# A change to a kernel

A Trainium2 kernel in Tile for eight cores. Each change is traced through the code before it is run; then its result is given, and at the end why.

## The inputs

From the reference program:

~~~python
kernel_name = 'mk_seq_preln_d1_jaxref_r8_300691'
~~~

The reference program's inputs, by name, type and shape, before any split over the cores:

~~~text
L0_attn_x: bfloat16 [16, 256, 128]
L0_attn_W_qkv: bfloat16 [128, 384]
L0_attn_ln_gamma: bfloat16 [8]
L0_attn_ln_beta: bfloat16 [8]
L0_attn_W_proj: bfloat16 [128, 128]
L0_attn_b_proj: bfloat16 [128]
L0_ffn_Wqkv: bfloat16 [6, 128, 3072]
L0_ffn_q_scale: bfloat16 [6, 64]
L0_ffn_k_scale: bfloat16 [6, 64]
L0_ffn_Wo: bfloat16 [6, 1024, 128]
L0_ffn_ln_g: bfloat16 [6, 128]
L0_ffn_ln_b: bfloat16 [6, 128]
L0_ffn_W1: bfloat16 [6, 128, 682]
L0_ffn_b1: bfloat16 [6, 682]
L0_ffn_W2: bfloat16 [6, 341, 128]
L0_ffn_b2: bfloat16 [6, 128]
~~~

## The kernel

This version passes the check below. Parts that the changes do not touch are left out, as marked.

~~~python
import re
from contextlib import nullcontext
import numpy as np
import concourse.tile as tile
from concourse import mybir
BF = mybir.dt.bfloat16
F32 = mybir.dt.float32
A = mybir.AluOpType
F = mybir.ActivationFunctionType
LNEXP = "natural_log_exp_and_others"
GELU = "gelu_and_others"
DEPTH = 6
BIAS = 5.829
POOLQ = (3,)
STICK = 1.895
OFF = {
    "ACT:V": -1.54,
    "ACT:Vm": -6.22,
    "ACT:ct": 1.24,
    "ACT:dlg2": -1.58,
    "ACT:ge": 4.75,
    "ACT:lk": 2.06,
    "ACT:lnlg": -5.63,
    "ACT:lnsq": -1.32,
    "ACT:lq": 19.21,
    "ACT:o0l0": -8.06,
    "ACT:o0l1": -1.36,
    "ACT:o0r0": 0.36,
    "ACT:o0r1": 0.09,
    "ACT:q0l1": -7.97,
    "ACT:q0r0": 4.73,
    "ACT:q0r1": -2.06,
    "ACT:q0s1": -0.26,
    "ACT:rawk": 1.57,
    "ACT:rb0": -1.06,
    "ACT:rb1": 2.40,
    "ACT:rec1": -5.50,
    "ACT:rk": -2.15,
    "ACT:rq": 4.35,
    "ACT:vec": 7.26,
    "DVE:O0n": 1.36,
    "DVE:On": 10.84,
    "DVE:W0c": -6.19,
    "DVE:b1e": 0.71,
    "DVE:cen": -7.97,
    "DVE:hh": 11.29,
    "DVE:inv": -6.91,
    "DVE:kr": -3.83,
    "DVE:mine": 9.39,
    "DVE:ones": 2.89,
    "DVE:q0f": 4.18,
    "DVE:q0n0": -8.60,
    "DVE:q0n1": 17.81,
    "DVE:qsbc": -7.61,
    "DVE:qv": 8.28,
    "DVE:rCk": 8.24,
    "DVE:rawk": 2.63,
    "DVE:rawq": -19.84,
    "DVE:s": 4.03,
    "DVE:selb": -11.73,
    "DVE:selr": 1.11,
    "DVE:t": 8.95,
    "DVE:vTb": 1.55,
    "DVE:x1": 1.06,
    "DVE:x1b": -1.12,
    "DVE:xT": -1.16,
    "DVE:xa": 2.20,
    "DVE:xb": 15.10,
    "DVE:xf": 3.95,
    "DVE:xo": -4.96,
    "PE:O0n|Wp": -13.62,
    "PE:P|Vm": 2.10,
    "PE:W0c|z": -1.17,
    "PE:Ws|xs": -0.45,
    "PE:Wv|xs": 1.49,
    "PE:W|vTb": -8.22,
    "PE:W|xn": 2.83,
    "PE:W|z": 9.44,
    "PE:cen|x1b": 1.98,
    "PE:ct|q0s0": -3.55,
    "PE:ct|q0s1": -3.36,
    "PE:ct|vec": -3.94,
    "PE:ct|xin": -1.93,
    "PE:ct|xo": 4.65,
    "PE:k0m|q0f": 2.77,
    "PE:rec0|selr": 2.81,
    "PE:rk|selb": 4.06,
    "PE:rq|selb": -0.38,
    "PE:sqq|wsel": -0.75,
    "POOL:On": -4.58,
    "POOL:Vm": -8.24,
    "POOL:Ws": -6.03,
    "POOL:hh": -2.97,
    "POOL:qr": -1.06,
    "POOL:qsb": 5.20,
    "POOL:rawq": 21.16,
    "POOL:sqq": 1.81,
    "POOL:v": -2.06,
    "POOL:xf": 0.31,
    "SP:W": -0.08,
    "SP:Wo": 0.41,
    "SP:Wp": -11.33,
    "SP:Wv": -18.27,
    "SP:ct": 6.35,
    "SP:kbd": 8.80,
}
PSUM = {"ev": 2, "so": 3, "ho": 1, "tr": 2}
T = 256
DI = 341
CH = ((0, 128), (128, 128), (256, 85))
def input_shard_spec():
    return {"L0_attn_x": (("core_a", "core_b", "hbm"), None, None)}
def _tables():
    half = np.arange(0, 64, 2, dtype=np.float64)
    inv_freq = 1.0 / 10000.0 ** (half / 64)
    t = np.arange(T, dtype=np.float64)
    ang = inv_freq[:, None] * t[None, :]
    base = (half + 0.4 * 64) / (1.4 * 64)
    power = (t - T // 2) / 16
    sc = base[:, None] ** power[None, :]
    c = np.cos(ang)
    tn = np.sin(ang) / c
    perm = np.arange(T).reshape(2, 4, 32).transpose(0, 2, 1).reshape(-1)
    ctab = np.stack([c * sc, (c / sc)[:, perm]], 1) * 1024.0
    ctab = np.tile(ctab, (4, 1, 1)).reshape(128, 2 * T)
    tk = tn[:, perm]
    ttab = np.tile(np.stack([tn, -tn, tk, -tk], 1), (4, 1, 1)).reshape(128, 4 * T)
# ... lines 128 to 137 left out
    onesc = np.stack([np.tile(((np.arange(32) // 8) == cc) * 1.0, (128, 1)) for cc in range(4)], 1).reshape(128, 128)
    parts = dict(ident=ident, hm=hm, bd8=bd8, onesc=onesc, oneh=oneh, mask=mask, ctab=ctab, ttab=ttab)
    off, o = {}, 0
    for k, v in parts.items():
        off[k] = (o, v.shape[1])
        o += v.shape[1]
    return np.concatenate([np.asarray(v, np.float32) for v in parts.values()], 1), off
def _npbf(x):
    import ml_dtypes
    return x.astype(ml_dtypes.bfloat16)
LN_FUNCS = (F.Ln, F.Exp)
BW = {"SP": 0.05, "ACT": 0.05, "POOL": 0.5}
def _side(t):
    out, cur = [], None
    for tok in t.replace("(", " ( ").replace(")", " ) ").split():
        if tok == "(":
            cur = []
        elif tok == ")":
            out.append(cur)
            cur = None
        elif cur is not None:
            cur.append(tok)
        else:
            out.append([tok])
    return out
def _rearrange(arr, pat, **sizes):
    lhs, rhs = (_side(t) for t in pat.split("->"))
    dims = []
    for grp, n in zip(lhs, arr.shape):
        known = 1
        for x in grp:
            known *= sizes.get(x, 1)
        for x in grp:
            if x not in sizes:
                sizes[x] = n // known
        dims += grp
    arr = arr.reshape([sizes[x] for x in dims])
    order = [x for grp in rhs for x in grp]
    arr = arr.transpose([dims.index(x) for x in order])
    return arr.reshape([int(np.prod([sizes[x] for x in grp])) for grp in rhs])
class View:
    def __init__(self, tile_, arr, ops):
        self.tile, self.arr, self.ops = tile_, arr, ops
    @property
    def shape(self):
        return self.arr.shape
    def __getitem__(self, i):
        return View(self.tile, self.arr[i], self.ops + [lambda v: v[i]])
    def rearrange(self, p, **k):
        return View(self.tile, _rearrange(self.arr, p, **k), self.ops + [lambda v: v.rearrange(p, **k)])
    def unsqueeze(self, i):
        return View(self.tile, np.expand_dims(self.arr, i), self.ops + [lambda v: v.unsqueeze(i)])
    def broadcast_to(self, sh):
        return View(self.tile, np.broadcast_to(self.arr, sh), self.ops + [lambda v: v.broadcast_to(sh)])
    def bitcast(self, dt):
        return View(self.tile, self.arr[:, ::2], self.ops + [lambda v: v.bitcast(dt)])
    def real(self):
        v = self.tile.get()
        for f in self.ops:
            v = f(v)
        return v
class Lazy:
    def __init__(self, make, shape, dtype, name):
        self.make, self.shape, self.dtype, self.name, self.t = make, list(shape), dtype, name, None
        self.arr = np.arange(int(np.prod(shape)), dtype=np.int32).reshape(self.shape)
        self.row = int(np.prod(self.shape[1:]))
    def __getitem__(self, i):
        return View(self, self.arr[i], [lambda v: v[i]])
    def get(self):
        if self.t is None:
            self.t = self.make()
        return self.t
class Op:
    __slots__ = ("eng", "fn", "dur", "preds", "succs", "npred", "ready", "prio", "start", "end", "tab", "mark", "bias",
                 "alloc", "mode", "pos", "outn", "strm", "lab", "dma", "idx", "tiles")
class Rec:
    def __init__(self, nc):
        self.nc = nc
        self.ops, self.acc = [], {}
        self.psum, self.rot, self.tag_of = {}, {}, {}
        self.mark, self.bias = None, 0.0
        for name, eng in (("vector", "DVE"), ("scalar", "ACT"), ("tensor", "PE"), ("gpsimd", "POOL"), ("sync", "SP")):
            setattr(self, name, Eng(self, eng, getattr(nc, name)))
    def tile(self, t, tag, bufs, psum):
        name = t.name
        if psum:
            self.psum[name] = tag
        else:
            self.rot.setdefault((tag, bufs), []).append(name)
    @staticmethod
    def region(v):
        a = v.arr
        f = a[0] % v.tile.row
        return v.tile.name, int(a.flat[0]) // v.tile.row, int(a[-1].flat[0]) // v.tile.row + 1, int(f.min()), int(f.max()) + 1
    def add(self, eng, obj, m, a, k):
        aps = [x for x in list(a) + list(k.values()) if isinstance(x, View)]
        out = k["out"] if "out" in k else a[0]
        op = Op()
        op.outn = out.tile.name
        op.idx, op.eng, op.mark, op.bias = len(self.ops), eng, self.mark, self.bias
        self.mark = None
        real = lambda x: x.real() if isinstance(x, View) else x
        op.fn = lambda: getattr(obj, m)(*[real(x) for x in a], **{n: real(x) for n, x in k.items()})
        op.preds, op.succs, op.tiles = {}, [], set()
        op.tab = op.alloc = op.mode = op.dma = None
        strip = lambda t: re.sub(r"_\d+_\d+$|\d+$", "", t)
        if eng == "PE":
            use = sorted(x.tile.name for x in aps if x.tile.name not in self.psum)
            op.lab = f"PE:{strip(use[0])}|{strip(use[-1])}"
        else:
            op.lab = f"{eng}:{strip(out.tile.name)}"
        free = int(np.prod(out.shape[1:]))
        isps = lambda x: x.tile.name in self.psum
        anyps = any(isps(x) for x in aps)
        if m == "dma_start":
            op.dur = BW[eng]
            n = int(np.prod(out.shape)) * 2
            op.dma = n / 180e3 if "kbd" in out.tile.name else n / 330e3
        elif eng == "PE":
            kk, mm = a[1].shape[0], a[1].shape[-1]
            q = lambda v: 32 if v <= 32 else 64 if v <= 64 else 128
            op.mode = (q(kk), q(mm))
            op.dur = free / 2400 + 0.003
            r0, c0 = self.region(a[1])[1] // 32, self.region(out)[1] // 32
            op.pos = [(r0 + i) * 4 + c0 + j for i in range(op.mode[0] // 32) for j in range(op.mode[1] // 32)]
        elif eng == "ACT":
            op.dur = (0.051 if isps(a[1]) else 0.092) + free / 1200
            if any(isinstance(k.get(x), View) for x in ("bias", "scale")):
                op.dur += 0.093
            f = a[2]
            op.tab = "G" if f == F.Gelu else "L" if f in LN_FUNCS else None
        elif eng == "DVE":
            bf = all(x.tile.dtype == BF for x in aps) and not anyps
            sp = 1.0
            if bf and m == "tensor_tensor":
                sp = 2.0
            elif bf and m in ("tensor_copy", "tensor_scalar", "memset"):
                sp = 4.0
            elif m == "reciprocal":
                sp = 0.125
            op.dur = 0.065 + free / 960 / sp
        else:
            op.dur = 0.03 + free / 1200 if m == "memset" else 0.09 + 2 * free / 1000
        for x in aps:
            wr = x is out
            name, p0, p1, f0, f1 = self.region(x)
            op.tiles.add(name)
            lst = self.acc.setdefault(name, [])
            for (q0, q1, g0, g1, o, w) in lst:
                if (wr or w) and o is not op and p0 < q1 and q0 < p1 and (
                        (f0 < g1 and g0 < f1) or (wr and w and name in self.psum)):
                    self.edge(o, op, raw=w)
            lst.append((p0, p1, f0, f1, op, wr))
            if name in self.psum and len(lst) == 1:
                op.alloc = name
            elif name in self.psum and lst[0][4] is not op:
                self.edge(lst[0][4], op, raw=False)
        self.ops.append(op)
        return op
    def edge(self, a, b, raw=True):
        if a.dma is not None:
            lat = ("d", 0)
        elif a.eng == b.eng:
            lat = 0.0 if a.eng == "PE" or not raw else 0.13
        else:
            lat = 0.18
        cur = b.preds.get(a.idx)
        if cur is None or (isinstance(cur, float) and (isinstance(lat, tuple) or lat > cur)):
            b.preds[a.idx] = lat
    def schedule(self):
        ops = self.ops
        for (tag, bufs), names in self.rot.items():
            for i in range(bufs, len(names)):
                prev = self.acc.get(names[i - bufs], [])
                nxt = self.acc.get(names[i], [])
                if not nxt:
                    continue
                for x in prev:
                    for y in nxt:
                        if x[4] is not y[4] and (y[5] or y is nxt[0]):
                            self.edge(x[4], y[4], raw=False)
        for o, nx in zip(ops, ops[1:]):
            o.succs = []
            if o.mark == "mask":
                for p, lat in nx.preds.items():
                    if p != o.idx:
                        o.preds.setdefault(p, lat)
        ops[-1].succs = []
        for o in ops:
            o.npred = len(o.preds)
            for p, lat in o.preds.items():
                ops[p].succs.append((o, lat))
        full = lambda o, lat: (2.3 + o.dma) if isinstance(lat, tuple) else lat
        indeg = [o.npred for o in ops]
        order = [o for o in ops if o.npred == 0]
        for o in order:
            for s2, _ in o.succs:
                indeg[s2.idx] -= 1
                if indeg[s2.idx] == 0:
                    order.append(s2)
        assert len(order) == len(ops)
        for o in reversed(order):
            o.prio = o.dur + max([full(o, lat) + s2.prio for s2, lat in o.succs], default=0.0)
        for o in ops:
            o.prio += o.bias + OFF.get(o.lab, 0.0)
            o.ready = 0.0
        left = {}
        for o in ops:
            for t in o.tiles:
                if t in self.psum:
                    left[t] = left.get(t, 0) + 1
        slots = {tag: [0.0] * n for tag, n in PSUM.items()}
        tend = {}
        avail = {e: [] for e in ("DVE", "ACT", "PE", "POOL", "SP")}
        free = {e: 0.0 for e in avail}
        for o in ops:
            if o.npred == 0:
                avail[o.eng].append(o)
        rem = [o.npred for o in ops]
        table, gleft, dmafree = "L", 0, 1.0
        lastmode = None
        posfree = [0.0] * 16
        out = []
        n = 0
        INF = 1e18
        while n < len(ops):
            best = None
            for e, lst in avail.items():
                t_e, cand = INF, None
                for o in lst:
                    r = o.ready
                    if o.alloc is not None:
                        sl = slots[self.psum[o.alloc]]
                        r = max(r, min(sl)) if sl else INF
                    if o.tab is not None and table == "G" and o.tab == "L":
                        r = INF
                    if table == "G" and o.alloc is not None and o.mark != "pf" and self.psum[o.alloc] == "so":
                        r = INF
                    if o.tab == "G" and table == "L":
                        r = max(r, free[e]) + 1.28
                    r = max(r, free[e])
                    if r < t_e - 0.03 or (cand is not None and r < t_e + 0.03 and o.prio > cand.prio):
                        t_e, cand = min(r, t_e) if cand is not None and r >= t_e else r, o
                if cand is not None and (best is None or t_e < best[0]):
                    best = (t_e, e)
            assert best is not None and best[0] < INF, "no runnable op"
            t_e, e = best
            cand, cr = None, 0
            for o in avail[e]:
                r = o.ready
                if o.alloc is not None:
                    sl = slots[self.psum[o.alloc]]
                    r = max(r, min(sl)) if sl else INF
                if o.tab == "L" and table == "G":
                    r = INF
                if table == "G" and o.alloc is not None and o.mark != "pf" and self.psum[o.alloc] == "so":
                    r = INF
                pr = o.prio + (STICK if e == "PE" and o.mode == lastmode else 0.0)
                if r <= t_e + 0.03 and (cand is None or pr > cp):
                    cand, cr, cp = o, r, pr
            if cand is None:
                for o in avail[e]:
                    if o.tab == "G" and table == "L":
                        cand, cr = o, o.ready
            o = cand
            avail[e].remove(o)
            start = max(free[e], cr)
            if o.tab == "G" and table == "L":
                out.append((start, len(out), "G"))
                start = max(start, free[e]) + 1.28
                table, gleft = "G", 3
            if e == "PE":
                if lastmode is not None and lastmode != o.mode:
                    start = max([start] + posfree) + 0.1
                lastmode = o.mode
                start = max([start] + [posfree[i] for i in o.pos])
                for i in o.pos:
                    posfree[i] = start + o.dur
            o.start, o.end = start, start + o.dur
            out.append((start, len(out), o))
            if o.tab == "G":
                gleft -= 1
                if gleft == 0:
                    out.append((o.end, len(out), "L"))
                    table = "L"
                    o_end2 = o.end + 1.28
                else:
                    o_end2 = o.end
            elif o.mark == "pregelu" and slots["so"]:
                out.append((o.end, len(out), "G"))
                table, gleft = "G", 3
                o_end2 = o.end + 1.28
            else:
                o_end2 = o.end
            if e == "PE":
                o_end2 = start + 0.026
            free[e] = o_end2
            n += 1
            done = o.end
            if o.dma is not None:
                st = max(o.end + 1.3, dmafree)
                dmafree = st + o.dma
                done = dmafree + 0.9
            if o.alloc is not None:
                sl = slots[self.psum[o.alloc]]
                sl.remove(min(sl))
            for t in o.tiles:
                if t in self.psum:
                    left[t] -= 1
                    tend[t] = max(tend.get(t, 0.0), done)
                    if left[t] == 0:
                        slots[self.psum[t]].append(tend[t] + 0.18)
            for s2, lat in o.succs:
                s2.ready = max(s2.ready, done + (0.0 if isinstance(lat, tuple) else lat))
                rem[s2.idx] -= 1
                if rem[s2.idx] == 0:
                    avail[s2.eng].append(s2)
        out.sort(key=lambda x: (x[0], x[1]))
        return [x[2] for x in out], max(o.end for o in ops)
    def emit(self, tc):
        order, est = self.schedule()
        self.est = est
        with tc.manual_schedule():
            self.nc.scalar.preload_act_table_set(LNEXP)
            for o in order:
                if o == "G":
                    self.nc.scalar.preload_act_table_set(GELU)
                elif o == "L":
                    self.nc.scalar.preload_act_table_set(LNEXP)
                else:
                    o.fn()
class Eng:
    def __init__(self, rec, eng, obj):
        self._r, self._e, self._o = rec, eng, obj
    def __getattr__(self, m):
        return lambda *a, **k: self._r.add(self._e, self._o, m, a, k)
class K:
    def __init__(self, tc, ins, outs):
        self.tc, self.ins, self.outs = tc, ins, outs
        self.nc = Rec(tc.nc)
    def ps(self, tag="tr", shape=(128, 512), dt=F32):
        self.n = getattr(self, "n", 0) + 1
        nm = f"ps{self.n}"
        t = Lazy(lambda: self.pp.tile(list(shape), dt, name=nm, tag=tag, bufs=PSUM[tag]), shape, dt, nm)
        self.nc.tile(t, tag, PSUM[tag], True)
        return t
    SHARE = dict(q0l0="fa", q0l1="fa", q0r0="fb", q0r1="fb", lnlg="fa", lnrs="fb", lk="fa", lq="fa", dlg="fa",
                 o0l0="fa", o0l1="fa", o0r0="fb", o0r1="fb", lnsq="ba", q0s0="ba", q0s1="ba", q0n0="bb", q0n1="bb",
                 xb="bc", z="bd", x1b="bc", q0f="bd2", xn="bc", O0n="bd", xo="bc", xn0="fb",
                 P="sqk", rb0="sqq", rb1="kr")
    TWO = ("fa", "fb", "ba", "bb", "bc", "xs", "xf", "v", "dlg2")
    def w(self, b, name, shape, dt=BF):
        self.n = getattr(self, "n", 0) + 1
        tag = self.SHARE.get(name, name)
        bufs = 2 if tag in self.TWO else 1
        sh, nm = [128] + list(shape), f"{name}_{b}_{self.n}"
        t = Lazy(lambda: self.wp.tile(sh, dt, name=nm, tag=f"{tag}_{b}", bufs=bufs), sh, dt, nm)
        self.nc.tile(t, f"{tag}_{b}", bufs, False)
        return t
    def lt(self, shape, dt, name, tag, bufs=2):
        t = Lazy(lambda: self.lp.tile(list(shape), dt, name=name, tag=tag, bufs=bufs), shape, dt, name)
        self.nc.tile(t, "lp" + tag, bufs, False)
        return t
    def tile(self, shape, dt, name):
        return Lazy(lambda: self.cp.tile(list(shape), dt, name=name), shape, dt, name)
    def hp(self, n=0):
        return nullcontext()
    def setup(self):
        nc, ins = self.nc, self.ins
# ... lines 507 to 511 left out
        self.xin = self.tile([128, 4, 128], BF, name="xin")
        vec0 = self.tile([32, 128], BF, name="vec0")
        vec = self.tile([96, 128], BF, name="vec")
        nc.vector.memset(vec0[:], 0.0)
        nc.vector.memset(vec[:], 0.0)
        nc.sync.dma_start(out=self.xin[:], in_=x[:, :, :].rearrange("b (t p) c -> p (b t) c", p=128))
        ct = self.tile([128, tab.shape[1]], BF, name="ct")
        a0 = off["oneh"][0]
        nc.scalar.dma_start(out=ct[:, 0:a0], in_=dt[:, 0:a0])
        self.W0 = self.tile([128, 384], BF, name="W0")
        nc.sync.dma_start(out=self.W0[:], in_=ins["L0_attn_W_qkv"][:, :])
# ... lines 523 to 526 left out
        self.Wp0 = self.tile([128, 128], BF, name="Wp0")
        nc.sync.dma_start(out=self.Wp0[:], in_=ins["L0_attn_W_proj"][:, :])
        self.c = {k: ct[:, o : o + n] for k, (o, n) in off.items()}
        self.tabs = (ct, dt, a0)
        self.vi = {}
        r = 0
        def put(name, n, src, cols=(0, 128)):
            nonlocal r
            self.vi[name] = r
            g.dma_start(out=vec[r : r + n, cols[0] : cols[1]], in_=src)
            r += n
        self.vi["qs"] = r
        for qk, key in enumerate(("L0_ffn_q_scale", "L0_ffn_k_scale")):
            g.dma_start(out=vec[r : r + 12, :].rearrange("a (q p) -> a q p", q=4),
                        in_=ins[key][:, :].rearrange("l (h p) -> (l h) p", h=2).unsqueeze(1).broadcast_to((12, 4, 32)))
            r += 12
        qsb = self.tile([128, 2, 6, 64], BF, name="qsb")
        for qk, key in enumerate(("L0_ffn_q_scale", "L0_ffn_k_scale")):
            g.dma_start(out=qsb[:, qk], in_=ins[key][:, :].unsqueeze(0).broadcast_to((128, 6, 64)))
        put("lng", 6, ins["L0_ffn_ln_g"][:, :])
        put("lnb", 6, ins["L0_ffn_ln_b"][:, :])
        for ag in range(2):
            for c, (o, n) in enumerate(CH):
                put(f"b1_{ag}{c}", 6, ins["L0_ffn_b1"][:, ag * DI + o : ag * DI + o + n], (0, n))
        self.vec, self.nv, self.qraw, self.vec0 = vec, r, qsb, vec0
        cen = self.tile([128, 128], BF, name="cen")
        ones = self.tile([128, 128], BF, name="ones")
        nc.vector.memset(ones[:], 1.0 / 128)
        nc.vector.tensor_scalar(cen[:], self.c["ident"], 1.0 / 128, None, A.subtract)
        self.c["cen"], self.c["ones"], self.c["seld"] = cen[:], ones[:], self.c["oneh"]
        W0c = self.tile([128, 2, 16, 8], BF, name="W0c")
        self.W0c = W0c
        src = self.W0[:, 0:256].rearrange("p (h d) -> p h d", d=8)
        s0 = self.tile([128, 32], F32, name="s0")
        nc.vector.tensor_reduce(s0[:], src, axis=mybir.AxisListType.X, op=A.add)
        nc.vector.tensor_scalar(s0[:], s0[:], 0.125, None, A.mult)
        nc.vector.tensor_tensor(W0c[:].rearrange("p a h d -> p (a h) d"), src,
                                s0[:].unsqueeze(2).broadcast_to((128, 32, 8)), A.subtract)
        self.hmf = self.tile([128, 4], F32, name="hmf")
        nc.vector.tensor_copy(self.hmf[:], self.c["hm"])
        self.kbd, self.Vm, self.On, self.hh, self.acc = [], [], [], [], []
        for b in range(2):
            vm = self.tile([128, 2, 4, 128], BF, name=f"Vm{b}")
            g.memset(vm[:].rearrange("p a b c -> p (a b c)").bitcast(F32), 0.0)
            self.Vm.append(vm)
        for b in range(2):
            kb = self.tile([128, 4, 2, 2, 4, 128], BF, name=f"kbd{b}")
            g.memset(kb[:].rearrange("p a b c d e -> p (a b c d e)").bitcast(F32), 0.0)
            self.kbd.append(kb)
            on = self.tile([128, 4, 2, 258], BF, name=f"On{b}")
            g.memset(on[:, :, :, ::257], 0.0)
            self.On.append(on)
            hh = self.tile([128, 3, 258], BF, name=f"hh{b}")
            g.memset(hh[:, :, ::257], 0.0)
            g.memset(hh[64:96, 2, 1:257], 1.0)
            self.hh.append(hh)
        self.L = {}
    def setup1(self):
        nc, cp = self.nc, self.cp
        pv = self.ps()
        nc.tensor.matmul(pv[:, 0:32], self.vec0[:], self.c["ident"][0:32, 0:32], start=True, stop=True)
        self.v0 = self.tile([128, 4], F32, name="v0")
        nc.vector.tensor_copy(self.v0[:], pv[:, 0:4])
    def setup2(self):
        nc, cp = self.nc, self.cp
        nv = self.nv
        ct, dt, a0 = self.tabs
        nc.sync.dma_start(out=ct[:, a0:], in_=dt[:, a0:])
        pv = self.ps()
        nc.tensor.matmul(pv[:, 0:nv], self.vec[0:nv, :], self.c["ident"][0:nv, 0:nv], start=True, stop=True)
        self.vT = self.tile([128, nv], F32, name="vT")
        nc.vector.tensor_copy(self.vT[:], pv[:, 0:nv])
        self.vTb = self.tile([128, nv], BF, name="vTb")
        nc.vector.tensor_copy(self.vTb[:], pv[:, 0:nv])
        selb = self.tile([128, 4, 4, 32], BF, name="selb")
        selr = self.tile([128, 4, 2, 2, 64], BF, name="selr")
        idv = self.c["ident"].rearrange("p (j c x) -> p c j x", c=2, j=2)
        nc.vector.tensor_copy(selb[:], self.c["ident"].rearrange("p (g x) -> p g x", g=4)[:, :, 0:4].unsqueeze(3)
                              .broadcast_to((128, 4, 4, 32)))
        for j in range(2):
            nc.vector.tensor_copy(selr[:, :, j], idv[:, :, j, 0:4].rearrange("p c r -> p r c").unsqueeze(3)
                                  .broadcast_to((128, 4, 2, 64)))
        self.c["selb"] = selb[:].rearrange("p a b c -> p (a b c)")
        self.c["selr"] = selr[:].rearrange("p a b c d -> p (a b c d)")
    def setup3(self):
        nc, cp = self.nc, self.cp
        q0 = self.vi["qs"]
        qv = self.tile([128, 24], F32, name="qv")
        t1 = self.tile([128, 24], F32, name="t1")
        nc.vector.tensor_tensor(t1[:], self.vT[:, q0 : q0 + 24], self.vT[:, q0 : q0 + 24], A.mult)
        nc.vector.tensor_scalar(t1[:], t1[:], 1e-24, 2e-12, A.is_lt, A.mult)
        nc.vector.tensor_tensor(qv[:], self.vT[:, q0 : q0 + 24], t1[:], A.add)
        nc.vector.scalar_tensor_tensor(qv[:], qv[:], 2.0**-20, qv[:], A.mult, A.mult)
        inv = self.tile([128, 24], F32, name="inv")
        nc.vector.reciprocal(inv[:], qv[:])
        self.wsel = self.tile([128, 24, 32], BF, name="wsel")
        nc.vector.tensor_tensor(self.wsel[:], self.c["oneh"].unsqueeze(1).broadcast_to((128, 24, 32)),
                                inv[:].unsqueeze(2).broadcast_to((128, 24, 32)), A.mult)
        t2 = self.tile([128, 768], F32, name="t2")
# ... lines 626 to 628 left out
        self.qsb = self.tile([128, 2, 6, 2, 32], BF, name="qsbc")
        nc.vector.tensor_tensor(self.qsb[:].rearrange("p a b c d -> p (a b c d)"), qf, t2[:], A.add)
    def load_layer(self, l):
        nc, ins = self.nc, self.ins
        n = lambda s: f"{s}{l}"
        W = self.lt([128, 2048], BF, n("W"), "W", 1)
# ... lines 635 to 650 left out
    def prep_layer(self, l):
        nc = self.nc
        n = lambda s: f"{s}{l}"
        L = self.L[l]
        W, W1 = L["W"], L["W1"]
        Ws = self.lt([128, 2, 4, 2, 4, 32], BF, n("Ws"), "Ws")
        for qk in (1, 0):
            for h in range(2):
                nc.gpsimd.tensor_tensor(
                    Ws[:, qk, :, h],
                    W[:, qk * 1024 : qk * 1024 + 1024].rearrange("p (g r h d) -> p g r h d", g=4, r=4, h=2)[:, :, :, h],
                    self.qsb[:, qk, l, h].unsqueeze(1).unsqueeze(1).broadcast_to((128, 4, 4, 32)), A.mult)
        b1 = self.lt([128, 6], F32, n("b1e"), "b1e")
        pb = self.ps()
        for ag in range(2):
            for c, (o, k) in enumerate(CH):
                nc.tensor.matmul(pb[0:k, ag * 3 + c : ag * 3 + c + 1], W1[:, ag * DI + o : ag * DI + o + k],
                                 self.vTb[:, self.vi["lnb"] + l : self.vi["lnb"] + l + 1], start=True, stop=True)
        vi = self.vi["b1_00"] + l
        bv = b1[:].rearrange("p (a c) -> p a c", a=2)
        pbv = pb[:, 0:6].rearrange("p (a c) -> p a c", a=2)
        vv = self.vT[:, vi : vi + 31 : 6].rearrange("p (a c) -> p a c", a=2)
        nc.vector.tensor_tensor(bv[:, :, 0:2], pbv[:, :, 0:2], vv[:, :, 0:2], A.add)
        nc.vector.tensor_tensor(bv[0:85, :, 2], pbv[0:85, :, 2], vv[0:85, :, 2], A.add)
        L["Ws"], L["b1"] = Ws, b1
    def act(self, out, in_, f, **kw):
        return self.nc.scalar.activation(out, in_, f, **kw)
    def ln(self, b, xb, out, g=None):
        nc = self.nc
        xc = self.ps("ho")
        nc.tensor.matmul(xc[:, 0:T], self.c["cen"], xb, start=True, stop=True)
        sq = self.w(b, "lnsq", [T])
        self.act(sq[:], xc[:, 0:T], F.Square)
        va = self.ps()
        nc.tensor.matmul(va[:, 0:T], self.c["ones"], sq[:], start=True, stop=True)
        lg = self.w(b, "lnlg", [T], F32)
        self.act(lg[:], va[:, 0:T], F.Ln, bias=1e-5)
        rs = self.w(b, "lnrs", [T], F32)
        if g is not None:
            nc.mark = "pregelu"
        self.act(rs[:], lg[:], F.Exp, scale=-0.5)
        if g is None:
            out(xc[:, 0:T], rs[:])
        else:
            nc.vector.scalar_tensor_tensor(out, xc[:, 0:T], g, rs[:], A.mult, A.mult)
    def attn0(self, b):
        nc, c = self.nc, self.c
        px = self.ps(dt=BF, shape=(128, 1024))
        for t in range(2):
            nc.tensor.transpose(px[:, 128 * t : 128 * t + 128], self.xin[:, 2 * b + t, :], c["ident"])
        xT = self.w(b, "xT", [T], F32)
        nc.vector.tensor_copy(xT[:], px[:, 0:T])
        xb = self.w(b, "xb", [T])
        nc.vector.tensor_copy(xb[:], px[:, 0:T])
        z = self.w(b, "z", [T])
        self.ln(b, xb[:], lambda xc, rs: nc.vector.tensor_tensor(z[:], xc, rs, A.mult))
        yield
        gam = self.v0[:, 0:1]
        bet = self.v0[:, 1:2]
        qn = []
        for qk in range(2):
            pq = self.ps("so")
            nc.tensor.matmul(pq[:, 0:T], self.W0c[:, qk].rearrange("p h d -> p (h d)"), z[:], start=True, stop=True)
            sq = self.w(b, f"q0s{qk}", [T])
            self.act(sq[:], pq[:, 0:T], F.Square)
            pv = self.ps()
            nc.tensor.matmul(pv[:, 0:T], c["bd8"], sq[:], start=True, stop=True)
            lg = self.w(b, f"q0l{qk}", [T], F32)
            self.act(lg[:], pv[:, 0:T], F.Ln, bias=1e-5)
            rs = self.w(b, f"q0r{qk}", [T], F32)
            self.act(rs[:], lg[:], F.Exp, scale=-0.5)
            q = self.w(b, f"q0n{qk}", [T])
            nc.vector.scalar_tensor_tensor(q[:], pq[:, 0:T], gam, rs[:], A.mult, A.mult)
            qn.append(q)
        q = self.w(b, "q0f", [T])
        nc.vector.tensor_scalar(q[:], qn[0][:], bet, None, A.add)
        km = self.w(b, "k0m", [4, T])
        hmf = self.hmf
        for cc in range(4):
            nc.vector.tensor_scalar(km[:, cc], qn[1][:], bet, hmf[:, cc : cc + 1], A.add, A.mult)
        Vm = self.Vm[b]
        for w2 in range(2):
            pv = self.ps("ev")
            nc.tensor.matmul(pv[:, 0:128], z[:, 128 * w2 : 128 * w2 + 128], self.W0[:, 256:384], start=True, stop=True)
            for cc in range(4):
# ... lines 736 to 739 left out
        P = self.w(b, "P", [4, 4, 2, 64])
        for Rp in range(2):
            S = [self.ps("so") for _ in range(2)]
            for cc in range(4):
                for w2 in range(2):
                    for u in range(2):
                        for Ri in range(2):
                            R = 2 * Rp + Ri
# ... lines 748 to 754 left out
        O = [self.ps("so") for _ in range(2)]
# ... lines 756 to 765 left out
        On = self.w(b, "O0n", [2, 2, 64])
# ... lines 767 to 781 left out
        xf = self.w(b, "xf", [T + 1], F32)
        xs = self.w(b, "xs", [T + 1])
        nc.gpsimd.memset(xf[0:64, T : T + 1], 0.0)
        nc.gpsimd.memset(xf[64:128, 0:1], 0.0)
        def skew(xc, rs):
            nc.vector.tensor_tensor(xf[0:64, 0:T], xc[0:64, :], rs[0:64, :], A.mult)
            nc.vector.tensor_tensor(xf[64:128, 1 : T + 1], xc[64:128, :], rs[64:128, :], A.mult)
            nc.vector.tensor_copy(xs[:], xf[:])
# ... lines 790 to 792 left out
    def layer(self, b, l):
        nc, c = self.nc, self.c
        L = self.L[l]
        xs = self.xs[b]
# ... lines 797 to 801 left out
        kr = self.w(b, "kr", [4, 2, T])
        def rawp(qk):
            for g in range(4):
                pq = self.ps("ev")
                for h in range(2):
                    o = pq[:, h * T : h * T + T]
                    nc.tensor.matmul(o if qk == 0 else o.rearrange("p (v a w) -> p v a w", v=2, w=4),
                                     L["Ws"][:, qk, g, h].rearrange("p r d -> p (r d)"), x0 if qk == 0 else xp,
                                     start=True, stop=True)
                self.act(raw[qk][:, g].rearrange("p h t -> p (h t)"), pq[:], F.Copy)
                eng = nc.vector if qk == 1 else nc.gpsimd
                r2 = raw[qk][:, g].rearrange("p h t -> p (h t)")
                eng.tensor_tensor(sq[qk][:, g].rearrange("p h t -> p (h t)"), r2, r2, A.mult)
# ... lines 815 to 829 left out
                        nc.tensor.matmul(pr[:, gi * T : gi * T + T], c["selb"][:, 128 * g : 128 * g + 128], rr[:],
                                         start=True, stop=True)
# ... lines 832 to 834 left out
        qr = self.w(b, "qr", [4, 2, T])
# ... lines 836 to 865 left out
        V = self.w(b, "V", [8, 4, 64])
        Wv = L["Wv"][:].rearrange("p (g r d) -> p r g d", g=4, r=4)
        for w2 in range(4):
            pv = self.ps("ev")
# ... lines 870 to 884 left out
        P = self.w(b, "P", [4, 8, 64])
        for g in range(4):
            S = self.ps("so")
# ... lines 888 to 898 left out
        On = self.On[b]
        for j in range(2):
# ... lines 901 to 913 left out
            for rp in range(2):
                pr = self.ps("ev")
                for ri in range(2):
                    r = 2 * rp + ri
                    nc.tensor.matmul(pr[:, ri * T : ri * T + T], c["selr"][js, 128 * (2 * r + j) : 128 * (2 * r + j) + 128],
                                     rec[js], start=True, stop=True)
                self.act(rb[:, 2 * rp : 2 * rp + 2], pr[:].rearrange("p (r t) -> p r t", r=2), F.Copy)
                O = [self.ps("so") for _ in range(2)]
# ... lines 922 to 949 left out
        hh = self.hh[b]
# ... lines 951 to 953 left out
                p = self.ps("so")
# ... lines 955 to 971 left out
        xf = self.w(b, "xf", [T + 1], F32)
        nc.vector.tensor_tensor(xf[:], y2[:, 0 : T + 1], xa[:], A.add)
        self.xf[b], self.xs[b] = xf, xsn
        yield
    def fin(self, b):
        nc = self.nc
        xo = self.w(b, "xo", [T])
        xf, x1 = self.xf[b], self.x1[b]
        nc.vector.tensor_tensor(xo[0:64, :], xf[0:64, 0:T], x1[0:64, :], A.add)
        nc.vector.tensor_tensor(xo[64:128, :], xf[64:128, 1 : T + 1], x1[64:128, :], A.add)
        for t in range(2):
            pt = self.ps(dt=BF, shape=(128, 1024))
            nc.tensor.transpose(pt[:, 0:128], xo[:, t::2], self.c["ident"])
            nc.vector.tensor_copy(self.mine[:, b, t], pt[:, 0:128])
        yield
# ... lines 987 to 1016 left out
    def run(self):
        tc, nc = self.tc, self.nc
        with tc.sbuf_pool(name="cp", bufs=1) as self.cp, tc.sbuf_pool(name="lp", bufs=2) as self.lp, \
                tc.sbuf_pool(name="wp", bufs=1) as self.wp, tc.psum_pool(name="pp", bufs=6) as self.pp:
            self.mine = self.tile([128, 2, 2, 128], BF, name="mine")
# ... lines 1022 to 1037 left out
def kernel(tc: tile.TileContext, ins: dict, outs: list) -> None:
    K(tc, ins, outs).run()
~~~

## The check

Each version is built for the chip and then run in the instruction-level simulator with its race detector on. The run must end, and the outputs must be finite and agree with the reference within bounds. A version can fail by a data race, a semaphore race, a deadlock, NaN or inf, wrong values, a read of memory that it has not written, or a refusal by the build. The simulator fills memory that was never written with NaN and refuses most reads of bytes that still belong to an earlier tile. Tile gives a tile its slot at its first write; tiles of one tag take their slots in the order in which the code first writes them, while other ready work may be reordered; a deadlock over slots is found when the kernel is built. The race detector takes semaphore waits and drains, with what follows from them, as order. Queue order serves between TensorE's matmuls and transposes, except in the row-tile case below; on another engine it does not order a compute instruction's write after an earlier compute instruction's read, whatever the distance. It also counts as data races, when nothing orders them, two engines on one PSUM bank and 32-partition quadrant, reads included; two matmuls from different row tiles of one tiling mode into one bank and quadrant; and two Pool instructions in which different Q7 cores both read or both write the same 16 partitions, the cores being counted from each operand's start partition. A wait on an engine's compute instruction covers its earlier compute instructions. Most reads of SBUF or PSUM bytes last written under another tensor's name are refused, padding included.

## Change 1, to the kernel above

~~~diff
--- before.py
+++ after.py
@@ -11,100 +11,119 @@
 GELU = "gelu_and_others"
 DEPTH = 6
 BIAS = 5.829
+PHASE = 0.0
 POOLQ = (3,)
 STICK = 1.895
 OFF = {
-    "ACT:V": -1.54,
-    "ACT:Vm": -6.22,
-    "ACT:ct": 1.24,
-    "ACT:dlg2": -1.58,
+    "ACT:P": -6.96,
+    "ACT:V": -7.23,
+    "ACT:Vm": 4.03,
+    "ACT:ct": -4.56,
+    "ACT:dlg2": 2.89,
     "ACT:ge": 4.75,
     "ACT:lk": 2.06,
-    "ACT:lnlg": -5.63,
-    "ACT:lnsq": -1.32,
+    "ACT:lnlg": -4.64,
+    "ACT:lnsq": 0.92,
     "ACT:lq": 19.21,
     "ACT:o0l0": -8.06,
     "ACT:o0l1": -1.36,
-    "ACT:o0r0": 0.36,
+    "ACT:o0r0": 0.67,
     "ACT:o0r1": 0.09,
-    "ACT:q0l1": -7.97,
-    "ACT:q0r0": 4.73,
-    "ACT:q0r1": -2.06,
+    "ACT:q0l1": -8.81,
+    "ACT:q0r0": 13.61,
+    "ACT:q0r1": -2.78,
+    "ACT:q0s0": -0.05,
     "ACT:q0s1": -0.26,
     "ACT:rawk": 1.57,
     "ACT:rb0": -1.06,
     "ACT:rb1": 2.40,
-    "ACT:rec1": -5.50,
-    "ACT:rk": -2.15,
+    "ACT:rec0": 2.52,
+    "ACT:rec1": -4.32,
+    "ACT:rk": -3.10,
     "ACT:rq": 4.35,
-    "ACT:vec": 7.26,
+    "ACT:vec": 3.26,
     "DVE:O0n": 1.36,
-    "DVE:On": 10.84,
-    "DVE:W0c": -6.19,
-    "DVE:b1e": 0.71,
-    "DVE:cen": -7.97,
+    "DVE:On": 11.11,
+    "DVE:W0c": -3.51,
+    "DVE:b1e": -19.59,
+    "DVE:cen": -13.03,
     "DVE:hh": 11.29,
-    "DVE:inv": -6.91,
-    "DVE:kr": -3.83,
+    "DVE:hmf": 12.96,
+    "DVE:inv": -13.73,
+    "DVE:k0m": 4.61,
+    "DVE:kr": -5.71,
     "DVE:mine": 9.39,
     "DVE:ones": 2.89,
-    "DVE:q0f": 4.18,
-    "DVE:q0n0": -8.60,
+    "DVE:q0f": 9.44,
+    "DVE:q0n0": -8.35,
     "DVE:q0n1": 17.81,
+    "DVE:qr": 5.42,
     "DVE:qsbc": -7.61,
-    "DVE:qv": 8.28,
+    "DVE:qv": 1.44,
     "DVE:rCk": 8.24,
-    "DVE:rawk": 2.63,
-    "DVE:rawq": -19.84,
-    "DVE:s": 4.03,
-    "DVE:selb": -11.73,
-    "DVE:selr": 1.11,
-    "DVE:t": 8.95,
+    "DVE:rawk": -0.67,
+    "DVE:rawq": -18.50,
+    "DVE:s": 12.99,
+    "DVE:selb": 0.83,
+    "DVE:selr": -1.76,
+    "DVE:t": 8.54,
+    "DVE:v": 9.02,
+    "DVE:vT": 5.58,
     "DVE:vTb": 1.55,
+    "DVE:wsel": -0.74,
+    "DVE:wu": -0.77,
     "DVE:x1": 1.06,
     "DVE:x1b": -1.12,
-    "DVE:xT": -1.16,
+    "DVE:xT": 3.00,
     "DVE:xa": 2.20,
-    "DVE:xb": 15.10,
+    "DVE:xb": 0.79,
     "DVE:xf": 3.95,
     "DVE:xo": -4.96,
+    "DVE:z": -2.40,
     "PE:O0n|Wp": -13.62,
     "PE:P|Vm": 2.10,
-    "PE:W0c|z": -1.17,
-    "PE:Ws|xs": -0.45,
+    "PE:W0c|z": 4.44,
+    "PE:Ws|xs": -1.32,
     "PE:Wv|xs": 1.49,
-    "PE:W|vTb": -8.22,
+    "PE:W|vTb": -7.13,
     "PE:W|xn": 2.83,
-    "PE:W|z": 9.44,
+    "PE:W|z": 8.07,
     "PE:cen|x1b": 1.98,
-    "PE:ct|q0s0": -3.55,
+    "PE:cen|xb": -0.36,
+    "PE:cen|xs": -3.09,
+    "PE:ct|q0s0": -7.89,
     "PE:ct|q0s1": -3.36,
-    "PE:ct|vec": -3.94,
-    "PE:ct|xin": -1.93,
-    "PE:ct|xo": 4.65,
+    "PE:ct|vec": -5.92,
+    "PE:ct|xin": 1.43,
+    "PE:ct|xo": 0.87,
     "PE:k0m|q0f": 2.77,
-    "PE:rec0|selr": 2.81,
-    "PE:rk|selb": 4.06,
-    "PE:rq|selb": -0.38,
+    "PE:rec0|selr": 2.28,
+    "PE:rk|selb": 8.49,
+    "PE:rq|selb": 0.32,
     "PE:sqq|wsel": -0.75,
-    "POOL:On": -4.58,
+    "POOL:On": -0.12,
     "POOL:Vm": -8.24,
     "POOL:Ws": -6.03,
-    "POOL:hh": -2.97,
+    "POOL:hh": -8.98,
+    "POOL:kbd": -6.55,
     "POOL:qr": -1.06,
-    "POOL:qsb": 5.20,
+    "POOL:qsb": 3.30,
     "POOL:rawq": 21.16,
-    "POOL:sqq": 1.81,
+    "POOL:sqq": 8.79,
     "POOL:v": -2.06,
-    "POOL:xf": 0.31,
-    "SP:W": -0.08,
+    "POOL:vec": -5.07,
+    "POOL:xf": -2.63,
+    "SP:W": -3.45,
     "SP:Wo": 0.41,
-    "SP:Wp": -11.33,
+    "SP:Wp": -8.07,
     "SP:Wv": -18.27,
     "SP:ct": 6.35,
     "SP:kbd": 8.80,
+    "SP:xin": 6.64,
 }
-PSUM = {"ev": 2, "so": 3, "ho": 1, "tr": 2}
+PSUM = {"ev": 2, "so": 3, "tr": 2, "wu": 1}
+TICK, WARM = 3.4133, 3060
+GAP = 0.2
 T = 256
 DI = 341
 CH = ((0, 128), (128, 128), (256, 85))
@@ -209,13 +228,13 @@
         return self.t
 class Op:
     __slots__ = ("eng", "fn", "dur", "preds", "succs", "npred", "ready", "prio", "start", "end", "tab", "mark", "bias",
-                 "alloc", "mode", "pos", "outn", "strm", "lab", "dma", "idx", "tiles")
+                 "alloc", "mode", "pos", "outn", "strm", "lab", "cols", "roww", "dma", "idx", "tiles")
 class Rec:
     def __init__(self, nc):
         self.nc = nc
         self.ops, self.acc = [], {}
         self.psum, self.rot, self.tag_of = {}, {}, {}
-        self.mark, self.bias = None, 0.0
+        self.mark, self.bias, self.warm = None, 0.0, None
         for name, eng in (("vector", "DVE"), ("scalar", "ACT"), ("tensor", "PE"), ("gpsimd", "POOL"), ("sync", "SP")):
             setattr(self, name, Eng(self, eng, getattr(nc, name)))
     def tile(self, t, tag, bufs, psum):
@@ -258,6 +277,8 @@
             q = lambda v: 32 if v <= 32 else 64 if v <= 64 else 128
             op.mode = (q(kk), q(mm))
             op.dur = free / 2400 + 0.003
+            op.cols = free
+            op.roww = kk / 128
             r0, c0 = self.region(a[1])[1] // 32, self.region(out)[1] // 32
             op.pos = [(r0 + i) * 4 + c0 + j for i in range(op.mode[0] // 32) for j in range(op.mode[1] // 32)]
         elif eng == "ACT":
@@ -276,6 +297,8 @@
             elif m == "reciprocal":
                 sp = 0.125
             op.dur = 0.065 + free / 960 / sp
+            if m == "scalar_tensor_tensor" and isinstance(a[2], View):
+                op.dur += 0.065
         else:
             op.dur = 0.03 + free / 1200 if m == "memset" else 0.09 + 2 * free / 1000
         for x in aps:
@@ -347,6 +370,7 @@
                 if t in self.psum:
                     left[t] = left.get(t, 0) + 1
         slots = {tag: [0.0] * n for tag, n in PSUM.items()}
+        assert self.warm is None or self.warm[0].tile.name in self.acc
         tend = {}
         avail = {e: [] for e in ("DVE", "ACT", "PE", "POOL", "SP")}
         free = {e: 0.0 for e in avail}
@@ -357,6 +381,11 @@
         table, gleft, dmafree = "L", 0, 1.0
         lastmode = None
         posfree = [0.0] * 16
+        cols = {}
+        def pe_rate(k):
+            if cols.get(k - 1, 0) < WARM:
+                return 1.2
+            return 1.95 if cols.get(k - 2, 0) >= WARM else 2.4
         out = []
         n = 0
         INF = 1e18
@@ -406,14 +435,38 @@
                 out.append((start, len(out), "G"))
                 start = max(start, free[e]) + 1.28
                 table, gleft = "G", 3
+            dur = o.dur
             if e == "PE":
+                t = max([free[e]] + posfree)
+                while start - t > GAP and self.warm is not None:
+                    n_ = int(min(512, (start - t - 0.05) * 1900)) // 32 * 32
+                    if n_ < 64:
+                        break
+                    k = int((t + PHASE) / TICK)
+                    if cols.get(k, 0) > WARM + 300:
+                        nt = (k + 1) * TICK - PHASE + 0.01
+                        if nt >= start:
+                            break
+                        t = nt
+                        continue
+                    rate = pe_rate(k)
+                    out.append((t, len(out), n_))
+                    cols[k] = cols.get(k, 0) + n_
+                    t += n_ / rate / 1000
+                    free[e] = t
+                    posfree = [t] * 16
+                    lastmode = (128, 128)
+                start = max(start, free[e])
                 if lastmode is not None and lastmode != o.mode:
                     start = max([start] + posfree) + 0.1
                 lastmode = o.mode
                 start = max([start] + [posfree[i] for i in o.pos])
+                k = int((start + PHASE) / TICK)
+                dur = o.cols / pe_rate(k) / 1000 + 0.003
+                cols[k] = cols.get(k, 0) + o.cols * o.roww
                 for i in o.pos:
-                    posfree[i] = start + o.dur
-            o.start, o.end = start, start + o.dur
+                    posfree[i] = start + dur
+            o.start, o.end = start, start + dur
             out.append((start, len(out), o))
             if o.tab == "G":
                 gleft -= 1
@@ -462,6 +515,9 @@
             for o in order:
                 if o == "G":
                     self.nc.scalar.preload_act_table_set(GELU)
+                elif isinstance(o, int):
+                    w, ps = self.warm[0].real(), self.warm[1].real()
+                    self.nc.tensor.matmul(ps[:, 0:o], w[:, 0:128], w[:, 0:o], start=True, stop=True)
                 elif o == "L":
                     self.nc.scalar.preload_act_table_set(LNEXP)
                 else:
@@ -564,6 +620,9 @@
                                 s0[:].unsqueeze(2).broadcast_to((128, 32, 8)), A.subtract)
         self.hmf = self.tile([128, 4], F32, name="hmf")
         nc.vector.tensor_copy(self.hmf[:], self.c["hm"])
+        wu = self.tile([128, 512], BF, "wu")
+        nc.vector.memset(wu[:], 0.0)
+        self.nc.warm = (wu[:], self.ps("wu")[:])
         self.kbd, self.Vm, self.On, self.hh, self.acc = [], [], [], [], []
         for b in range(2):
             vm = self.tile([128, 2, 4, 128], BF, name=f"Vm{b}")
@@ -677,7 +736,7 @@
         return self.nc.scalar.activation(out, in_, f, **kw)
     def ln(self, b, xb, out, g=None):
         nc = self.nc
-        xc = self.ps("ho")
+        xc = self.ps("so")
         nc.tensor.matmul(xc[:, 0:T], self.c["cen"], xb, start=True, stop=True)
         sq = self.w(b, "lnsq", [T])
         self.act(sq[:], xc[:, 0:T], F.Square)
~~~

### Trace

1. The hunks in order.
   - Constants: adds `PHASE`, many `OFF` priorities, and `TICK`, `WARM`, `GAP`. The PSUM tags become `{"ev": 2, "so": 3, "tr": 2, "wu": 1}`, so `ho` goes.
   - `Op.__slots__`: adds `cols` and `roww`. `Rec.__init__`: adds `warm`.
   - `add`: PE operations record `cols` and `roww`; a DVE `scalar_tensor_tensor` with a View scalar costs 0.065 more.
   - `schedule`: an assert on `warm`, a `pe_rate` model, and filler integers put into `out` before PE operations.
   - `emit`: an integer becomes a matmul from `wu` into the `wu` bank.
   - `setup`: allocates `wu` [128, 512] bf16, memsets it, makes one PSUM tile of tag `wu`.
   - `ln`: `xc` moves from tag `ho` to tag `so`.

2. PSUM space. Before: 2 + 3 + 1 + 2 = 8 banks. After: 2 + 3 + 2 + 1 = 8. The Trainium skill gives 8 banks of 2 KiB per partition, and a [128, 512] fp32 tile fills one. SBUF grows by 512 × 2 = 1024 bytes per partition for `wu`. The growth is small and the full total cannot be formed. No finding.

3. Priorities and durations. `OFF` changes only `o.prio`, which picks among operations whose `ready` is set by predecessors. An operation enters `avail` only when `rem` reaches 0. New priorities therefore cannot emit a recorded consumer before its recorded producer, apart from time ordering in the final sort: a successor's `ready` is at least `done` of its predecessor, later than the predecessor's start. Closed for recorded operations.

4. Attributes. `cols`, `roww` are set in the PE branch and read only under `e == "PE"`. `cand.prio` and `o.mode` are unchanged. `dur = o.dur` feeds `o.end` on all engines. An integer entry compares unequal to "G" and "L" and meets `isinstance(o, int)`. `n_` comes from `int(...) // 32 * 32`, a Python int. Closed.

5. `ln` on `so`. Could three slots hang the list scheduler? `xc` is freed after its last reader, the normalising DVE operation, and allocation follows `min(sl)`, with `INF` when no slot is free. In the `G` table, unmarked `so` allocations are held back, but `pregelu` switches early only if `slots["so"]` is not empty, and otherwise the G switch occurs at the first Gelu. The `pf` operations are in `layer`, partly left out. Nothing printed shows a cycle of three held slots, so this remains only a possibility.

6. Filler operands. The stationary is `w[:, 0:128]`, 128 × 128 bf16; the moving is `w[:, 0:o]`, o from 64 to 512; the output is `ps[:, 0:o]` fp32 within one bank. Legal shapes. Both start at partition 0 with K = 128, one row tile, and only PE touches this bank, so no bank collision arises. The bank is never read, so its values do not reach an output. `start=True` overwrites, so stale bits do not matter. Closed.

7. Who writes `wu` before the first filler reads it? The write is `nc.vector.memset(wu[:], 0.0)`, a recorded Op. The read is created directly in `emit` and never passes through `Rec.add`, so no `edge` joins the memset to any filler. The only guard is `assert self.warm is None or self.warm[0].tile.name in self.acc`, which tests that the memset was recorded, not that it has been emitted.

8. Times of the memset. At time 0 the DVE operations without predecessors printed in `setup` are the memsets of `vec0`, `vec`, `ones` and `wu`. A bf16 memset of 128 columns lasts 0.065 + 128/960/4 = 0.098. `wu` lasts 0.065 + 512/960/4 = 0.198. The `wu` memset has no recorded successor, so its priority is 0.198 − 0.77 = −0.57 plus a bias. `vec0`, `vec` and `ones` head long chains into DMAs, vectors and layer norms, so their priorities are much larger under a common bias. The scheduler takes the other three first, and `wu` starts near 3 × 0.098 = 0.295. Even if it moved up one place it would start at about 0.196; it would have to be first to start at 0.

9. Times of the first filler. The first PE operation needs DMA-loaded data: the transposes need `xin` and `ct`, and the `vec0`, `vec` matmuls need their rows and `ident`. A DMA finishes at `max(o.end + 1.3, dmafree) + o.dma + 0.9`, with `dmafree` 1.0 at first, so `start` exceeds 2.2. When that operation is picked, `t = max([free[e]] + posfree)` is max of zeros, 0.0. `start - t > GAP` holds. `n_ = min(512, ...)` is 512, as (2.2 − 0.05) × 1900 is above 4000. `k = int(0.0 / 3.4133)` is 0, `cols` is empty, rate is 1.2. `out.append((0.0, ..., 512))` follows; t becomes 0.427.

10. Could the order still come out right? The tail does `out.sort(key=lambda x: (x[0], x[1]))`. The filler's key is 0.0 and the memset's about 0.295, so the filler precedes it. Append order breaks only ties, and would save the memset only at start 0.0, which step 8 excludes. A middle filler at 0.427 or later does follow the memset, and late ones too; only the first is wrong.

11. What emission then does. On the first integer, `self.warm[0].real()` calls `Lazy.get`, which makes the `wu` tile, and the matmul reading `w[:, 0:128]` and `w[:, 0:512]` is issued inside `tc.manual_schedule()`. Dependencies follow traced accesses, so the later memset is ordered behind this read, as a write after a read. That is no race. The read has no earlier writer and the tile, whose slot comes with its first write, has none yet. No other printed line writes `wu`. A zero memset later does not help this matmul.

12. Weighing. The first fault met is this filler reading `wu` before any write, fixed by the deterministic priorities and times. Whether it is reported in the build or as a simulator refusal, its nature is a read of never-written memory. The possible `so` deadlock of step 5 is unsupported by printed lines. A left-out part of `run` setting unequal biases could move the memset, but it would need to come first of all. Forecast: failure by an unwritten read.

Verdict before the run: it reads memory that it has not written, or goes out of bounds (chance of passing: 14 in 100).

### Result

The version read memory that it had not written, or went out of bounds.

~~~text
concourse.bass_interp.WorkerFailure: Worker process crashed during simulation: 1 (exit code 1), 2 (exit code 1), 3 (exit code 1), 4 (exit code 1), 5 (exit code 1), 6 (exit code 1), 7 (exit code 1), 8 (exit code 1)
Worker 1 raised RuntimeError: Attempt to read data for sbuf tensor wu_117 (id: 10) accessed memory that's uninitialized
(The other workers' errors are in this exception's `raised`, and on stderr.)
~~~

## Trying a fix

Steps 7 to 10 found this fault: the refused SBUF tensor `wu_117` is the tile `wu`, read by a filler matmul emitted ahead of `nc.vector.memset(wu[:], 0.0)`. A repair must keep every filler behind that recorded write; the gap loop is where filler times are chosen.

~~~diff
--- before.py
+++ after.py
@@ -365,4 +365,5 @@
             o.prio += o.bias + OFF.get(o.lab, 0.0)
             o.ready = 0.0
+            o.end = 1e18
         left = {}
         for o in ops:
@@ -439,4 +440,6 @@
             if e == "PE":
                 t = max([free[e]] + posfree)
+                if self.warm is not None:
+                    t = max(t, self.acc[self.warm[0].tile.name][0][4].end)
                 while start - t > GAP and self.warm is not None:
                     n_ = int(min(512, (start - t - 0.05) * 1900)) // 32 * 32
~~~

A filler now starts no earlier than the memset's end, so the sort places it later, and the traced read waits for the write. Before the memset is scheduled its `end` is 1e18, so the loop adds nothing. No tile or bank is added. Fewer early fillers shift `cols` and later start times slightly, so another emission order could expose a slot deadlock through `so`; recorded dependencies still hold, which makes this a small risk. Chance of passing: 88 in 100.

The patched version passed the check.

The pass confirms that the modelled start placed the filler too early. The patch cures the fault through the modelled time, adding no edge, and gives up only fillers before the memset's modelled end; the patched version was not run on a chip. The `1e18` default was not tested alone.

## Why change 1 failed

The rule that decides is the check's refusal to read memory that was never written. Before the change every printed matmul was a recorded `Op`, made through `Rec.add`, so an edge held it behind the writes of its operands. The new assert proves only that the memset was recorded.

On a chip (not run) the filler would multiply leftover bytes into the `wu` bank, which no printed line reads, so by the code only the checker objects.

The trace in hindsight. The forecast was right. Steps 7 to 10 decided it, and their 0.098, 0.198 and 0.427 hold on a recount, as do the 8 banks of step 2.

Step 4 is false in "`dur = o.dur` feeds `o.end` on all engines": on PE it is replaced by `dur = o.cols / pe_rate(k) / 1000 + 0.003`. This does not affect the finding.

Step 8's position of the memset rested on a common bias: `self.bias` starts at 0.0 in the printed code, and any other setting of it lies in lines left out. Step 12 left open whether build or simulator would object; the simulator did. Step 5's possible `so` deadlock did not arise in the patched version, which keeps those `so` lines and tag sizes.

To carry over. When a scheduler inserts instructions that bypass its recorded dependencies, check that each one is emitted after the write of each operand, whether its modelled start or an edge brings that about; an assert that the write was recorded does not place it first.
